# A change to a kernel

A Trainium2 kernel in raw Bass. Each change is traced through the code before it is run; then its result is given, and at the end why.

## The inputs

From the reference program:

~~~python
kernel_name = 'mk_conv_preact_d1_conv_nchw512_e91004'
_drawn_inputs = setup_inputs
def setup_inputs(seed: int = 0):
    np.random.seed(seed)
    _w = jnp.asarray
    def _rec_inputs():
        import jax
        import jax.numpy as jnp
        _gk = jax.random.key(seed)
        x = -7.109e-05 + 0.9999 * jax.random.normal(jax.random.fold_in(_gk, 1), (2, 512, 256, 256), jnp.float32)
        return x
    x = _rec_inputs()
    def _L0_conv_setup():
        import jax, jax.numpy as jnp
        import numpy as np
        B, C, H, W = (2, 512, 256, 256)
        EPS = 1e-05
        def _dwconv(x, k):
            return jax.lax.conv_general_dilated(x, k, window_strides=(1, 1), padding='VALID', dimension_numbers=('NCHW', 'OIHW', 'NCHW'), feature_group_count=x.shape[1])
        def _bn_relu(y, gamma, beta):
            m = jnp.mean(y, axis=(0, 2, 3), keepdims=True)
            v = jnp.var(y, axis=(0, 2, 3), keepdims=True)
            yn = (y - m) * jax.lax.rsqrt(v + EPS)
            return jax.nn.relu(yn * gamma.reshape(1, -1, 1, 1) + beta.reshape(1, -1, 1, 1))
        key = jax.random.key(seed)
        ks = jax.random.split(key, 11)
        inp = {'x': jax.random.normal(ks[0], (B, C, H, W), dtype=jnp.float32), 'w1': jax.random.normal(ks[1], (C, 1, H, 1), dtype=jnp.float32) * 0.05, 'w2': jax.random.normal(ks[2], (C, 1, 1, W), dtype=jnp.float32) * 0.05, 'g1': jax.random.uniform(ks[3], (C,), dtype=jnp.float32) + 0.5, 'b1': jax.random.normal(ks[4], (C,), dtype=jnp.float32) * 0.1, 'g2': jax.random.uniform(ks[5], (C,), dtype=jnp.float32) + 0.5, 'b2': jax.random.normal(ks[6], (C,), dtype=jnp.float32) * 0.1, 'lw1': jax.random.normal(ks[7], (2 * C, C), dtype=jnp.float32) * 0.02, 'lb1': jax.random.normal(ks[8], (2 * C,), dtype=jnp.float32) * 0.02, 'lw2': jax.random.normal(ks[9], (C, 2 * C), dtype=jnp.float32) * 0.02, 'lb2': jax.random.normal(ks[10], (C,), dtype=jnp.float32) * 0.02}
        return inp
    _L0_conv_all = _L0_conv_setup()
    _L0_conv_in = {k: v for k, v in _L0_conv_all.items() if k in ('w1', 'w2', 'g1', 'b1', 'g2', 'b2', 'lw1', 'lb1', 'lw2', 'lb2', )}
    del _L0_conv_all
    return {
        "x": x,
        "L0_conv_w1": _L0_conv_in["w1"],
        "L0_conv_w2": _L0_conv_in["w2"],
        "L0_conv_g1": _L0_conv_in["g1"],
        "L0_conv_b1": _L0_conv_in["b1"],
        "L0_conv_g2": _L0_conv_in["g2"],
        "L0_conv_b2": _L0_conv_in["b2"],
        "L0_conv_lw1": _L0_conv_in["lw1"],
        "L0_conv_lb1": _L0_conv_in["lb1"],
        "L0_conv_lw2": _L0_conv_in["lw2"],
        "L0_conv_lb2": _L0_conv_in["lb2"],
    }
def setup_inputs(seed=0):
    import zlib
    import numpy as np
    out = dict(_drawn_inputs(seed))
    spreads = {}
    factors = {'L0_conv_w1': 3.719,
     'L0_conv_w2': 181.262,
     'L0_conv_g1': 8.0,
     'L0_conv_b1': 17.115,
     'L0_conv_b2': 8.0,
     'L0_conv_lb1': 200.0,
     'L0_conv_lb2': 200.0,
     'L0_conv_g2': 8.0}
    for name, (base, spread) in spreads.items():
        noise = np.random.default_rng([zlib.crc32(name.encode()), seed]).standard_normal(out[name].shape)
        drawn = base * np.exp(spread * noise) if base else spread * noise
        out[name] = jnp.asarray(drawn.astype(out[name].dtype))
    for name, factor in factors.items():
        out[name] = (out[name] * factor).astype(out[name].dtype)
    return out
~~~

## The kernel

This version passes the check below. Parts that the changes do not touch are left out, as marked.

~~~python
import concourse.bass as bass
from concourse import mybir
from contextlib import ExitStack
P = 128
B, C, H, W = 2, 512, 256, 256
G = 32
CG = C // G
E = P // CG
JR = H // E
JH = JR // 2
UNITS = 2 * G
S = 9
HALF = JH * W
QG = 4
Q = G // QG
# ... lines 16 to 23 left out
DVE_ROWS = JH - POOL_ROWS
SET = 4
SETS = 4
LEFT = 32
FIRST = UNITS // 2
FG = G // 2
FQ = Q // 2
RING3 = 19
# ... lines 32 to 65 stand in the diff
    STORES[last_slot(_i)].append(("last", _i))
def landed(slot, key):
    return 16 * (LOADS[slot].index(key) + 1)
def written(slot, key):
    return 16 * (STORES[slot].index(key) + 1)
def conv_preact(nc, x, w1, w2, g1, b1, g2, b2, w2_rows, lw1, lb1, lw2, lb2, out):
# ... lines 72 to 75 left out
    AX = mybir.AxisListType
    x_v = x.rearrange("b (g c) (e j) w -> g (c e) b (j w)", c=CG, e=E)
    out_v = out.rearrange("b (g c) (e j) w -> g (c e) b (j w)", c=CG, e=E)
    with ExitStack() as ctx:
# ... lines 80 to 83 left out
        def sem(name):
            return ctx.enter_context(nc.semaphore(name))
        xs = sb("xs", [P, S, HALF])
        lw1_sb = xs[:, 3].rearrange("p (t o k) -> p t o k", t=CT, o=HT)
        lw2_sb = xs[:, 7].rearrange("p (o c) -> p o c", o=HT)
        taps = sb("taps", [P, 2, JR, 2 * CG])
# ... lines 90 to 107 left out
        row_mask = sb("row_mask", [P, 2])
# ... lines 109 to 121 left out
        y_part = sb("y_part", [P, 2, B * W])
        y_sum = sb("y_sum", [P, G, B])
        sq_sum = sb("sq_sum", [P, 2, G, B])
        nmean, var = sb("nmean", [P, QG * B + B]), sb("var", [P, QG * B + B])
        rstd_a = sb("rstd_a", [P, FQ, QG * B + B])
        nmr_a = sb("nmr_a", [P, FQ, QG * B + B])
        rstd_b = sb("rstd_b", [P, FG, 2 * B])
        nmr_b = sb("nmr_b", [P, FG, 2 * B])
# ... lines 130 to 141 left out
        prob_g = sb("prob_g", [P, G])
        scale = sb("scale", [P, B, G])
        shift = sb("shift", [P, B, G])
        ps_w2 = [pb("ps_w2_0"), pb("ps_w2_1")]
        ps_part = [pb("ps_part0"), pb("ps_part1")]
        ps_y1 = pb("ps_y1")
        ps_y2 = pb("ps_y2")
        ps_m = pb("ps_m")
        ps_l = pb("ps_l")
        x_loaded = [sem(f"x_loaded{s}") for s in range(S)]
        x_stored = [sem(f"x_stored{s}") for s in range(S)]
# ... lines 153 to 158 left out
        taps_ready = sem("taps_ready")
# ... lines 160 to 163 left out
        pe_read_x = sem("pe_read_x")
        rows_done = sem("rows_done")
        multiplied = sem("multiplied")
        added = sem("added")
        tree_done = sem("tree_done")
        squared = sem("squared")
        y2_done = sem("y2_done")
        part_copied = sem("part_copied")
        folded = sem("folded")
        y2_turned = sem("y2_turned")
        lw1_turned, lw1_copied = sem("lw1_turned"), sem("lw1_copied")
        mixed_ready, mixed_copied = sem("mixed_ready"), sem("mixed_copied")
        bias_done, bias_copied = sem("bias_done"), sem("bias_copied")
        moments_ready = sem("moments_ready")
        var_ready, rstd_ready = sem("var_ready"), sem("rstd_ready")
        off_ready, z_done = sem("off_ready"), sem("z_done")
        bn_ready, affine_ready, relu_done = sem("bn_ready"), sem("affine_ready"), sem("relu_done")
        dots_ready, logits_ready = sem("dots_ready"), sem("logits_ready")
        exp_asked, exp_done = sem("exp_asked"), sem("exp_done")
# ... lines 183 to 214 stand in the diff
                if n == 0 and s in (3, 7):
                    sp.wait_ge(mixed_copied, CT)
                    sp.wait_ge(bias_copied, 1)
                elif n:
                    before = LOADS[s][n - 1]
                    if before in STORES[s]:
                        sp.wait_ge(x_stored[s], written(s, before))
                    else:
                        free_of_statistics(before[1], before[2])
# ... lines 224 to 233 stand in the diff
            sp.dma_start(w1_sb[:], w1).then_inc(w1_loaded, 16)
            load(0, 1)
            load(1, 0)
            load(1, 1)
            sp.dma_start(w2_sb, w2).then_inc(w2_loaded, 16)
            for i, v in enumerate((g1, b1, g2, b2)):
                sp.dma_start(affine_in[:, i], v.unsqueeze(0).to_broadcast([GB, CG, G])).then_inc(small_loaded, 16)
            sp.dma_start(lb1_sb[:], lb1).then_inc(small_loaded, 16)
            sp.dma_start(bias[:], lb2).then_inc(small_loaded, 16)
            load(2, 0)
            load(2, 1)
            sp.dma_start(lw1_sb.rearrange("p (t b) o k -> p t b (o k)", b=B),
                         lw1.rearrange("(t p b) o -> p t b o", p=P, b=B)).then_inc(lw1_loaded, 16)
            sp.dma_start(lw2_sb, lw2.rearrange("(o p) c -> p o c", p=P)).then_inc(lw2_loaded, 16)
            for u in range(3, FIRST):
# ... lines 249 to 275 stand in the diff
        @block.gpsimd
        def _(pool):
            n = [0]
            def then_wait(ins):
                n[0] += 1
                ins.then_inc(pool_step, 1)
                pool.wait_ge(pool_step, n[0])
# ... lines 283 to 316 left out
            def tree_unit(u):
                g = u // 2
                for b in range(B):
# ... lines 320 to 328 left out
                    ).then_inc(multiplied, 1)
                for b in range(B):
                    pool.wait_ge(multiplied, 2 * u + b + 1)
# ... lines 332 to 339 left out
                for b in range(B):
                    pool.wait_ge(added, 4 * u + 2 + b + 1)
# ... lines 342 to 371 stand in the diff
                then_wait(nc.gpsimd.tensor_tensor(bn_rstd[:], bn_var[:], minus_half[:, 0:2], ALU.pow))
                if q:
                    pool.wait_ge(relu_done, 2 * q)
                then_wait(nc.gpsimd.tensor_tensor(bn_a[:], bn_rstd[:], affine[:, :, 0, q], ALU.mult))
                then_wait(nc.gpsimd.tensor_tensor(bn_m[:], bn_mv[:, :, 0], bn_a[:], ALU.mult))
# ... lines 377 to 393 left out
            for u in range(FIRST):
                tree_unit(u)
                setup(u)
                if u % 2 == 0 and u:
                    g = u // 2 + 1
                    pool.wait_ge(pe_read_x, 2 * (g - 1))
                    build(g)
                for q in range(FQ - 1):
                    if 2 * u == stage(q, 20):
                        group_factors(q)
                    if 2 * u == stage(q, 24):
                        channel_factors(q)
            group_factors(FQ - 1)
# ... lines 407 to 417 stand in the diff
            def spread_w2(g):
                if g >= 2:
                    pe.wait_ge(rows_done, SETS * 4 * (g - 1))
                    if g - 2 < FG:
                        pe.wait_ge(w2_copied, g - 1)
                nc.tensor.matmul(ps_w2[g % 2][:, 0:W], spread[:, g % GB, :], w2_c[:, g // GB, :],
                                 start=True, stop=True).then_inc(w2_ready, 1)
            def convolve(u):
                g, hf = u // 2, u % 2
                s = [slot_of(u, b) for b in range(B)]
                if hf == 0:
                    pe.wait_ge(taps_ready, g + 1)
                    if g >= 2:
                        pe.wait_ge(part_copied, 2 * (g - 1))
                for b in range(B):
                    pe.wait_ge(x_loaded[s[b]], landed(s[b], ("x", u, b)))
                for j in range(JH):
                    a = j % 4
# ... lines 436 to 441 stand in the diff
                q, a = g // QG, g % QG
                pe.wait_ge(part_copied, 2 * (g + 1))
                if a == 0 and q:
                    pe.wait_ge(z_done, 4 * q)
                    if q == FQ:
                        pe.wait_ge(prob_copied, 1)
                nc.tensor.matmul(ps_y1[32 * a:32 * a + 32, :], fold4[:], y_part[:, g % 2],
                                 start=True, stop=True).then_inc(folded, 1)
            def turn_rows(q):
                if q < FQ:
                    pe.wait_ge(y2_done, 2 * QG * (q + 1))
                else:
                    pe.wait_ge(rows_done, SETS * 4 * QG * (q + 1))
                if q:
                    pe.wait_ge(dots_ready, 2 * q)
                for e in range(E):
                    for a in range(QG):
                        last = nc.tensor.matmul(
                            ps_y2[32 * a:32 * a + 32, :].rearrange("p (b e j) -> p b e j", b=B, e=E)[:, :, e],
# ... lines 461 to 472 stand in the diff
                    pe.wait_ge(masks_summed, 1)
                    pe.wait_ge(filter_copied, 1)
# ... lines 475 to 494 stand in the diff
                    pe.wait_ge(lw1_copied, 2 * o)
                for t in range(CT):
                    last = nc.tensor.transpose(ps_m[:, t * P:(t + 1) * P], lw1_sb[:, t, o, :], ident[:])
                last.then_inc(lw1_turned, 1)
            def mix(t, os):
                if t and os[0] == 0:
                    pe.wait_ge(mixed_copied, t)
                for o in os:
                    last = nc.tensor.matmul(
                        ps_l[:], lw1_sb[:, t, o, :], lw2_sb[:, o, :], start=(o == 0), stop=(o == HT - 1))
                if os[-1] == HT - 1:
                    last.then_inc(mixed_ready, 1)
# ... lines 507 to 512 left out
            def add_logits(q):
                row, h = q // FQ, q % FQ // 2
                if q % FQ == 0:
                    pe.wait_ge(bias_copied, 1)
                    if row:
                        pe.wait_ge(exp_done, row)
                    nc.tensor.matmul(ps_l[0:1, :], one[:], bias[:], start=True, stop=False)
                pe.wait_ge(dots_ready, 2 * (q + 1))
                for b in range(B):
                    last = nc.tensor.matmul(ps_l[0:1, :], dots[:, q, b:b + 1], mixed[:, B * h + b, :],
                                            start=False, stop=(q % FQ == FQ - 1 and b == B - 1))
                if q % FQ == FQ - 1:
                    last.then_inc(logits_ready, 1)
            def spread_prob(row):
                pe.wait_ge(prob_ready, row + 1)
                for t in range(CT):
                    last = nc.tensor.matmul(ps_y1[:, t:t + 1], prob[:, t * P:(t + 1) * P], exp_sum[:],
                                            start=True, stop=True)
                last.then_inc(prob_turned, 1)
                pe.wait_ge(prob_copied, row + 1)
                nc.tensor.matmul(ps_m[:, 0:G], same[:], prob_m[:].rearrange("p l t -> p (l t)"),
                                 start=True, stop=True).then_inc(prob_spread, 1)
# ... lines 535 to 551 stand in the diff
                    pe.wait_ge(taps_summed, 1)
                    sums = tap_part[:].rearrange("p i (h d a) -> p i h d a", d=2, a=QG)
                    for d in range(2):
                        for a in range(QG):
                            last = nc.tensor.matmul(ps_m[32 * a:32 * a + 32, 8 * d:8 * d + 8], own2[:, d],
                                                    sums[:, :, :, d, a], start=True, stop=True)
                    last.then_inc(filter_sums, 1)
# ... lines 559 to 564 left out
                if 6 <= u <= 13:
                    if u == 6:
                        pe.wait_ge(lw2_loaded, 16)
                        pe.wait_ge(lw1_copied, 2 * HT)
# ... lines 569 to 589 stand in the diff
            def square(u, b):
# ... lines 591 to 597 stand in the diff
                act.wait_ge(w2_ready, g + 1)
                if g >= 2:
                    act.wait_ge(multiplied, 4 * (g - 1))
                nc.scalar.activation(w2_copy[:, g % 2], ps_w2[g % 2][:, 0:W], ACT.Identity
                                     ).then_inc(w2_copied, 1)
            def copy_parts(g):
                act.wait_ge(pe_read_x, 2 * (g + 1))
                if g >= 2:
                    act.wait_ge(folded, g - 1)
# ... lines 607 to 612 stand in the diff
                    nc.scalar.activation(
                        lw1_sb[:, :, o, :].rearrange("p t (a d c) -> p d t a c", d=2, a=QG)[:, d],
                        ps_m[:].rearrange("p (t d a c) -> p d t a c", t=CT, d=2, a=QG)[:, d], ACT.Identity
                    ).then_inc(lw1_copied, 1)
            def copy_mixed(t):
                act.wait_ge(mixed_ready, t + 1)
                nc.scalar.activation(mixed[:, t, :], ps_l[:], ACT.Identity).then_inc(mixed_copied, 1)
            def copy_bias():
# ... lines 621 to 628 stand in the diff
                if q:
                    act.wait_ge(dots_ready, 2 * q)
                if q == FQ:
                    act.wait_ge(prob_turned, 1)
                for i, y in enumerate((ps_y1, ps_y2)):
                    for b in range(B):
                        nc.scalar.activation(z[:, i, b * W:(b + 1) * W], y[:, b * W:(b + 1) * W], ACT.Identity,
                                             scale=r[:, b:b + 1], bias=off[:, i, b:b + 1]).then_inc(z_done, 1)
            def rectify(q):
                act.wait_ge(affine_ready, q + 1)
                for i, to in enumerate((z[:, 0], ps_y2[:])):
                    nc.scalar.activation(to, z[:, i], ACT.Relu, scale=bn_a[:, i:i + 1],
                                         bias=bn_b[:, i:i + 1]).then_inc(relu_done, 1)
# ... lines 642 to 645 left out
            def scaled_by_act(s, g, done, count):
                nc.scalar.activation(xs[:, s, :], xs[:, s, :], ACT.Identity,
                                     scale=scale[:, 0, g:g + 1], bias=shift[:, 0, g:g + 1]).then_inc(done, 1)
                act.wait_ge(done, count)
            def store(u, b, s):
                act.dma_start(out_v[u // 2, :, b, part_of(u)], xs[:, s, :]).then_inc(x_stored[s], 16)
            def rework(r):
                s = rework_slot(r)
# ... lines 654 to 662 stand in the diff
                    square(u, b)
                    if b == 0 and u % 2 == 0 and u:
                        copy_parts(u // 2 - 1)
                    if b == 0 and u % 2 and u // 2 + 1 < FG:
# ... lines 667 to 673 left out
                    for q in range(FQ - 1):
                        if 2 * u + b == stage(q, 23):
                            normalise(q)
                        if 2 * u + b == stage(q, 27):
                            rectify(q)
            copy_parts(FG - 1)
            normalise(FQ - 1)
            rectify(FQ - 1)
            exponential(0)
# ... lines 683 to 711 stand in the diff
                store(u, 1, last_slot(i))
        @block.vector
        def _(dve):
            n = [0]
            def then_wait(ins):
                n[0] += 1
                ins.then_inc(dve_step, 1)
                dve.wait_ge(dve_step, n[0])
            def setup(h):
                if h == 1:
                    dve.wait_ge(w1_loaded, 16)
                    dve.wait_ge(w2_loaded, 16)
                    for i, w in enumerate((w1_sb[:], w2_sb)):
                        last = nc.vector.tensor_reduce(tap_part[:, i], w, AX.X, ALU.add)
# ... lines 726 to 739 left out
            def multiply_rows(u, b):
# ... lines 741 to 749 left out
                rows = DVE_ROWS if u < FIRST else JH
                for first in range(0, rows, SET):
                    if sets[0] >= 2:
                        dve.wait_ge(rows_done, sets[0] - 1)
                    for j in range(first, min(first + SET, rows)):
                        row = (u % 2) * JH + j
                        last = nc.vector.scalar_tensor_tensor(
                            out=mul_junk[:, sets[0] % 2, j - first, :], in0=xs[:, s, j * W:(j + 1) * W], scalar=1.0, saturate=False,
                            in1=ps_w2[g % 2][:, 0:W], op0=ALU.mult, op1=ALU.mult,
                            accum_out=y2s[:, g % (2 * QG), b, row:row + 1])
                    last.then_inc(rows_done, 1)
                    sets[0] += 1
            def finish_rows(u):
                first = (u % 2) * JH + DVE_ROWS
                dve.wait_ge(tree_done, 2 * (u + 1))
# ... lines 765 to 774 stand in the diff
                then_wait(nc.vector.tensor_scalar(nmean[:, 0:width], ps_m[:, 0:width], -1.0, None, ALU.mult))
                then_wait(nc.vector.scalar_tensor_tensor(
                    out=var[:, 0:width], in0=ps_m[:, 0:width], scalar=1.0, in1=nmean[:, 0:width],
                    op0=ALU.mult, op1=ALU.mult))
                then_wait(nc.vector.tensor_tensor(ps_m[:, 64:64 + width], ps_m[:, width:2 * width], var[:, 0:width],
                                                  ALU.add))
                nc.vector.tensor_scalar(var[:, 0:width], ps_m[:, 64:64 + width], 0.0, EPS, ALU.max, ALU.add
                                        ).then_inc(var_ready, 1)
            def channel_moments(q):
                if q:
                    dve.wait_ge(affine_ready, q)
                for i in range(2):
                    dve.wait_ge(z_done, 4 * q + 2 * (i + 1))
                    last = nc.vector.bn_stats(bn_st[:, i], z[:, i])
                then_wait(last)
                for i in range(2):
                    last = nc.vector.bn_aggr(bn_mv[:, i], bn_st[:, i])
                last.then_inc(bn_ready, 1)
            def dot_products(q):
                dve.wait_ge(relu_done, 2 * (q + 1))
                for b in range(B):
                    nc.vector.scalar_tensor_tensor(
                        out=z[:, 1, b * W:(b + 1) * W], in0=z[:, 0, b * W:(b + 1) * W], scalar=1.0,
                        in1=ps_y2[:, b * W:(b + 1) * W], op0=ALU.mult, op1=ALU.mult,
                        accum_out=dots[:, q, b:b + 1]).then_inc(dots_ready, 1)
# ... lines 800 to 809 left out
            def coefficients_first_half(row):
# ... lines 811 to 813 left out
                for t in range(CT // 2):
                    nc.vector.tensor_tensor(views[0][:, t], facts[0][:, t], p_a[:, t], ALU.mult)
                    last = nc.vector.tensor_tensor(views[1][:, t], facts[1][:, t], p_a[:, t], ALU.mult)
                return last
            def coefficients_second_half(row):
                views = [t[:, row, FG:].rearrange("p (t l) -> p t l", l=GB) for t in (scale, shift)]
                facts = [t[:, :, row].rearrange("p (t l) -> p t l", l=GB) for t in (rstd_b, nmr_b)]
                nc.vector.tensor_tensor(views[0], facts[0], p_of_group[:, CT // 2:], ALU.mult)
                return nc.vector.tensor_tensor(views[1], facts[1], p_of_group[:, CT // 2:], ALU.mult)
            def scaled_by_dve(s, b, g):
# ... lines 824 to 837 stand in the diff
                    if b == 0 and u:
                        finish_rows(u - 1)
                    setup(2 * u + b)
                    for q in range(FQ - 1):
# ... lines 842 to 850 left out
            dot_products(FQ - 1)
            softmax(0)
            then_wait(coefficients_first_half(0))
            nc.vector.tensor_scalar(scale[:, 0, 0:FG], scale[:, 0, 0:FG], 1.0, None, ALU.add).then_inc(coefs_ready, 1)
# ... lines 855 to 881 stand in the diff
            then_wait(coefficients_second_half(1))
            then_wait(nc.vector.tensor_scalar(scale[:, 1], scale[:, 1], 1.0, None, ALU.add))
            for i, u in enumerate(LAST_ORDER):
                s = last_slot(i)
                if i >= HELD:
                    dve.wait_ge(x_loaded[s], landed(s, ("last", i)))
                scaled_by_dve(s, 1, u // 2).then_inc(scaled_last, 1)
def kernel(**inputs):
# ... lines 890 to 906 left out
    for name, v in laid.items():
        arrays[f"in_{name}"] = np.ascontiguousarray(v)
        args.append(nc.dram_tensor(f"in_{name}", v.shape, mybir.dt.from_np(v.dtype), kind="ExternalInput").ap())
# ... lines 910 to 913 left out
~~~

## The check

Each version is built for the chip and then run in the instruction-level simulator with its race detector on. The run must end, and the outputs must be finite and agree with the reference within bounds. A version can fail by a data race, a semaphore race, a deadlock, NaN or inf, wrong values, a read of memory that it has not written, or a refusal by the build. The simulator fills memory that was never written with NaN and refuses most reads of bytes that still belong to an earlier tile.

## Change 1, to the kernel above

~~~diff
--- before.py
+++ after.py
@@ -32,34 +32,39 @@
 KEPT = 4
 HELD = 5
 REWORK = FIRST - KEPT
-AHEAD = 3
-REWORK_AT = [u for u in range(FIRST + 1, UNITS - 4) if u not in (FIRST + 9, FIRST + 18)]
+REWORK_AT = list(range(FIRST + 1, UNITS - 6)) + [UNITS - 5, UNITS - 3]
+ACT_SCALES = G - 3
 LAST_ORDER = list(range(UNITS - HELD, UNITS)) + list(range(UNITS - HELD))
+def position(u, b):
+    return 2 * u + b if u < FIRST else 4 * (u // 2) + 2 * b + u % 2
+SEQUENCE = sorted(((u, b) for u in range(UNITS) for b in range(B)), key=lambda h: position(*h))
+def filters_before(u, b):
+    return u + 1 if u < FIRST else position(u, b) + 1 - FIRST
 def slot_of(u, b):
     if u < RING3:
         return u % 3 + 4 * b
     if u < FIRST:
         return u % 4 + 4 * b
     if b == 0:
-        return u % 4
-    return 8 if u == UNITS - 3 else 4 + u % 2 + 2 * (u >= UNITS - 2)
+        return (4, 5, 0, 1)[u % 4]
+    return {UNITS - 5: 2, UNITS - 2: 4, UNITS - 1: 5}.get(u, 6 + u % 2)
 def rework_slot(r):
-    return (8, 6, 7)[r % AHEAD]
+    return (8, 2, 3)[r % 3]
 def last_slot(i):
-    return (5, 4, 8, 6, 7, 0, 1, 2, 3)[i % S]
+    return (2, 6, 7, 4, 5, 3, 8, 0, 1)[i % S]
 LOADS = [[] for _ in range(S)]
 STORES = [[] for _ in range(S)]
-for _u in range(FIRST):
-    for _b in range(B):
-        LOADS[slot_of(_u, _b)].append(("x", _u, _b))
-for _u in range(FIRST, UNITS):
-    for _b in range(B):
-        LOADS[slot_of(_u, _b)].append(("x", _u, _b))
+for _u, _b in SEQUENCE[:2 * FIRST]:
+    LOADS[slot_of(_u, _b)].append(("x", _u, _b))
+for _u in range(FIRST - KEPT, FIRST):
+    STORES[slot_of(_u, 0)].append(("x", _u, 0))
 for _r in range(REWORK):
-    LOADS[rework_slot(_r)].insert(len(LOADS[rework_slot(_r)]) - 1, ("re", _r))
+    LOADS[rework_slot(_r)].append(("re", _r))
     STORES[rework_slot(_r)].append(("re", _r))
-for _u in range(FIRST - KEPT, UNITS):
-    STORES[slot_of(_u, 0)].append(("x", _u, 0))
+for _u, _b in SEQUENCE[2 * FIRST:]:
+    LOADS[slot_of(_u, _b)].append(("x", _u, _b))
+    if _b == 0:
+        STORES[slot_of(_u, 0)].append(("x", _u, 0))
 for _i in range(UNITS):
     if _i >= HELD:
         LOADS[last_slot(_i)].append(("last", _i))
@@ -183,32 +188,33 @@
         prob_ready, prob_turned, prob_copied, prob_spread, prob_taken = (
             sem(n) for n in ("prob_ready", "prob_turned", "prob_copied", "prob_spread", "prob_taken"))
         coefs_ready = sem("coefs_ready")
-        scaled_first, scaled_kept, reworked, scaled_last = (
-            sem(n) for n in ("scaled_first", "scaled_kept", "reworked", "scaled_last"))
+        scaled_kept = [sem("scaled_kept_dve"), sem("scaled_kept_act")]
+        scaled_first = [sem("scaled_first_dve"), sem("scaled_first_act")]
+        group_coefs, reworked, scaled_last = (sem(n) for n in ("group_coefs", "reworked", "scaled_last"))
         block = ctx.enter_context(nc.Block())
         def bc(ap, n):
             return ap.unsqueeze(len(ap.shape)).to_broadcast(list(ap.shape) + [n])
         def stage(q, n):
             return 16 * q + n
-        def batch_of(g):
-            return g // QG if g < FG else FQ + g - FG
-        def quad_of_batch(k):
-            if k < FQ:
-                return k
-            g = FG + k - FQ
-            if g == G - 1:
-                return Q - 1
-            return g // QG - 1 if g % QG == 0 and g > FG else None
+        def batch_of(g, b):
+            return g // QG if g < FG else FQ + 2 * (g - FG) + b
+        def group_of(k):
+            return (QG * k, None) if k < FQ else (FG + (k - FQ) // 2, (k - FQ) % 2)
+        def quad_of(k):
+            g, b = group_of(k)
+            return g // QG if k < FQ or (b and g % QG == QG - 1) else None
+        def width_of(k):
+            return QG * B + B if k < FQ else 1 if quad_of(k) is None else 1 + B
         def part_of(u):
             return slice((u % 2) * HALF, (u % 2 + 1) * HALF)
         @block.sync
         def _(sp):
             def free_of_statistics(u, b):
-                sp.wait_ge(rows_done, SETS * (2 * u + b + 1))
-                sp.wait_ge(squared, 2 * u + b + 1)
+                sp.wait_ge(rows_done, SETS * (position(u, b) + 1))
+                sp.wait_ge(squared, position(u, b) + 1)
                 if u < FIRST:
-                    sp.wait_ge(multiplied, 2 * u + b + 1)
-                sp.wait_ge(pe_read_x, u + 1)
+                    sp.wait_ge(multiplied, position(u, b) + 1)
+                sp.wait_ge(pe_read_x, filters_before(u, b))
             def load(u, b):
                 s = slot_of(u, b)
                 n = LOADS[s].index(("x", u, b))
@@ -224,10 +230,12 @@
                 sp.dma_start(xs[:, s, :], x_v[u // 2, :, b, part_of(u)]).then_inc(x_loaded[s], 16)
             def load_again(r):
                 s = rework_slot(r)
-                if r >= AHEAD:
-                    sp.wait_ge(x_stored[s], written(s, ("re", r - AHEAD)))
-                elif r:
-                    free_of_statistics(FIRST - 3 + r, 1)
+                n = LOADS[s].index(("re", r))
+                if n:
+                    before = LOADS[s][n - 1]
+                    if before[0] == "x":
+                        before = ("x", FIRST - KEPT + s, 0)
+                    sp.wait_ge(x_stored[s], written(s, before))
                 sp.dma_start(xs[:, s, :], x_v[r // 2, :, 0, part_of(r)]).then_inc(x_loaded[s], 16)
             sp.dma_start(w2_c[:], w2_rows.rearrange("(t p) w -> p t w", p=P)).then_inc(w2c_loaded, 16)
             load(0, 0)
@@ -249,27 +257,26 @@
                 for b in range(B):
                     load(u, b)
             load_again(0)
-            load(FIRST, 1)
-            load(FIRST + 1, 1)
-            load_again(1)
-            load_again(2)
+            for u, b in SEQUENCE[2 * FIRST:2 * FIRST + 4]:
+                load(u, b)
             for i in range(0, KEPT, 2):
                 u = FIRST - KEPT + i
-                sp.wait_ge(scaled_first, i // 2 + 1)
+                sp.wait_ge(scaled_kept[0], i // 2 + 1)
                 sp.dma_start(out_v[u // 2, :, 0, part_of(u)], xs[:, slot_of(u, 0), :]
                              ).then_inc(x_stored[slot_of(u, 0)], 16)
-            for u in range(FIRST, UNITS):
-                load(u, 0)
-                if u >= FIRST + 2:
-                    load(u, 1)
-                if u + 1 in REWORK_AT:
-                    load_again(AHEAD + REWORK_AT.index(u + 1))
+            load_again(1)
+            for g in range(FG + 1, G):
+                for b in range(B):
+                    for hf in range(2):
+                        load(2 * g + hf, b)
+                    if 2 * g + b in REWORK_AT:
+                        load_again(REWORK_AT.index(2 * g + b) + 1)
             for i in range(HELD, UNITS):
                 s, u = last_slot(i), LAST_ORDER[i]
-                if i < S:
-                    sp.wait_ge(x_stored[s], written(s, ("x", UNITS - S + i, 0)))
-                else:
-                    sp.wait_ge(x_stored[s], written(s, ("last", i - S)))
+                before = LOADS[s][LOADS[s].index(("last", i)) - 1]
+                if i >= S:
+                    before = ("last", i - S)
+                sp.wait_ge(x_stored[s], written(s, before))
                 sp.dma_start(xs[:, s, :], x_v[u // 2, :, 1, part_of(u)]).then_inc(x_loaded[s], 16)
             for s in range(S):
                 sp.wait_ge(x_stored[s], 16 * len(STORES[s]))
@@ -342,30 +349,25 @@
                     nc.gpsimd.tensor_tensor(tree[:, u % 2, b], prod[:, b, :, 0:32], prod[:, b, :, 32:64],
                                             ALU.add).then_inc(tree_done, 1)
             def group_factors(k):
-                q = quad_of_batch(k)
+                q, width = quad_of(k), width_of(k)
+                g, b = group_of(k)
                 if k < FQ:
-                    r, m, width = rstd_a[:, k], nmr_a[:, k], QG * B + B
+                    r, m = rstd_a[:, k], nmr_a[:, k]
                 else:
-                    r, m, width = rstd_b[:, k - FQ], nmr_b[:, k - FQ], (B if q is None else 2 * B)
+                    r, m = rstd_b[:, g - FG, b:], nmr_b[:, g - FG, b:]
                 pool.wait_ge(var_ready, k + 1)
                 def factors(cols):
                     then_wait(nc.gpsimd.tensor_tensor(r[:, cols], var[:, cols], minus_half[:, cols], ALU.pow))
                     return nc.gpsimd.tensor_tensor(m[:, cols], nmean[:, cols], r[:, cols], ALU.mult)
-                def offsets():
+                if q is not None:
+                    then_wait(factors(slice(width - B, width)))
                     if q:
                         pool.wait_ge(z_done, 4 * q)
                     nc.gpsimd.tensor_tensor(
                         off[:], m[:, width - B:width].unsqueeze(1).to_broadcast([P, 2, B]),
                         bc(tap_sum[:, q % 2, :, q // 2], B), ALU.mult).then_inc(off_ready, 1)
-                if k < FQ:
-                    then_wait(factors(slice(width - B, width)))
-                    offsets()
-                    factors(slice(0, width - B)).then_inc(rstd_ready, 1)
-                else:
-                    factors(slice(0, width)).then_inc(rstd_ready, 1)
-                    if q is not None:
-                        pool.wait_ge(rstd_ready, k + 1)
-                        offsets()
+                    width -= B
+                factors(slice(0, width)).then_inc(rstd_ready, 1)
             def channel_factors(q):
                 pool.wait_ge(bn_ready, q + 1)
                 then_wait(nc.gpsimd.tensor_tensor(bn_var[:], bn_mv[:, :, 1], eps[:], ALU.add))
@@ -407,11 +409,12 @@
             channel_factors(FQ - 1)
             for g in range(FG, G):
                 if g + 1 < G:
-                    pool.wait_ge(pe_read_x, 2 * g)
+                    pool.wait_ge(pe_read_x, filters_before(2 * g - 1, 1))
                     build(g + 1)
                 if g % QG == 2 and g // QG - 1 >= FQ:
                     channel_factors(g // QG - 1)
-                group_factors(batch_of(g))
+                for b in range(B):
+                    group_factors(batch_of(g, b))
             channel_factors(Q - 1)
         @block.tensor
         def _(pe):
@@ -436,6 +439,20 @@
                     last = nc.tensor.matmul(
                         ps_part[g % 2][32 * a:32 * a + 32, :], taps[:, g % 2, hf * JH + j, :],
                         xs[:, s[0]:s[1] + 1:s[1] - s[0], j * W:(j + 1) * W],
+                        start=(hf == 0 and j < 4), stop=(hf == 1 and j >= JH - 4))
+                last.then_inc(pe_read_x, 1)
+            def convolve_half(u, b):
+                g, hf, s = u // 2, u % 2, slot_of(u, b)
+                if hf == 0:
+                    if b == 0:
+                        pe.wait_ge(taps_ready, g + 1)
+                    pe.wait_ge(part_copied, 2 * g if g == FG else 2 * g - 1 + b)
+                pe.wait_ge(x_loaded[s], landed(s, ("x", u, b)))
+                for j in range(JH):
+                    a = j % 4
+                    last = nc.tensor.matmul(
+                        ps_part[b][32 * a:32 * a + 32, 0:W], taps[:, g % 2, hf * JH + j, :],
+                        xs[:, s, j * W:(j + 1) * W],
                         start=(hf == 0 and j < 4), stop=(hf == 1 and j >= JH - 4))
                 last.then_inc(pe_read_x, 1)
             def fold_parts(g):
@@ -461,12 +478,17 @@
                             sel[:, q % 2, e, :], y2s[:, (QG * q + a) % (2 * QG)], start=True, stop=True)
                 last.then_inc(y2_turned, 1)
             def moments(k):
-                q = quad_of_batch(k)
-                gs = slice(QG * k, QG * (k + 1)) if k < FQ else slice(FG + k - FQ, FG + k - FQ + 1)
-                n = B * (gs.stop - gs.start)
-                width = n if q is None else n + B
-                pe.wait_ge(squared, 4 * gs.stop)
-                pe.wait_ge(part_copied, 2 * gs.stop)
+                q, width = quad_of(k), width_of(k)
+                g, b = group_of(k)
+                if k < FQ:
+                    gs, bs, end = slice(g, g + QG), slice(0, B), g + QG
+                    pe.wait_ge(squared, 4 * end)
+                    pe.wait_ge(part_copied, 2 * end)
+                else:
+                    gs, bs = slice(g, g + 1), slice(b, b + 1)
+                    pe.wait_ge(squared, position(2 * g + 1, b) + 1)
+                    pe.wait_ge(part_copied, 2 * g + b + 1)
+                n = width if q is None else width - B
                 if k:
                     pe.wait_ge(var_ready, k)
                 if k == 0:
@@ -475,20 +497,20 @@
                     pe.wait_ge(lw1_copied, 2 * HT)
                 if k == FQ:
                     pe.wait_ge(prob_taken, 1)
-                d = (gs.start // QG) % 2
-                nc.tensor.matmul(ps_m[:, 0:n], row_mask[:, d:d + 1].to_broadcast([P, P]), y_sum[:, gs],
+                d = (g // QG) % 2
+                nc.tensor.matmul(ps_m[:, 0:n], row_mask[:, d:d + 1].to_broadcast([P, P]), y_sum[:, gs, bs],
                                  start=True, stop=True)
                 for hf in range(2):
                     last = nc.tensor.matmul(ps_m[:, width:width + n], share[:].to_broadcast([P, P]),
-                                            sq_sum[:, hf, gs], start=(hf == 0), stop=(hf == 1))
+                                            sq_sum[:, hf, gs, bs], start=(hf == 0), stop=(hf == 1))
                 if q is not None:
                     for a in range(QG):
-                        rows, g = slice(32 * a, 32 * a + 32), QG * q + a
+                        rows, ga = slice(32 * a, 32 * a + 32), QG * q + a
                         nc.tensor.matmul(ps_m[rows, n:width], row_mask[:, q % 2:q % 2 + 1].to_broadcast([P, 32]),
-                                         y_sum[:, g], start=True, stop=True)
+                                         y_sum[:, ga], start=True, stop=True)
                         for hf in range(2):
                             last = nc.tensor.matmul(ps_m[rows, width + n:2 * width], share[:].to_broadcast([P, 32]),
-                                                    sq_sum[:, hf, g], start=(hf == 0), stop=(hf == 1))
+                                                    sq_sum[:, hf, ga], start=(hf == 0), stop=(hf == 1))
                 last.then_inc(moments_ready, 1)
             def turn_lw1(o):
                 if o:
@@ -535,17 +557,17 @@
             def finish_row(row):
                 q = FQ * (row + 1) - 1
                 fold_parts(QG * (q + 1) - 1)
-                moments(batch_of(QG * (q + 1) - 1))
+                moments(batch_of(QG * (q + 1) - 1, 1))
                 turn_rows(q)
                 add_logits(q)
                 spread_prob(row)
             pe.wait_ge(w2c_loaded, 16)
             pe.wait_ge(masks_built, 1)
             spread_w2(0)
-            for u in range(UNITS):
+            for u in range(FIRST):
                 g, hf = u // 2, u % 2
                 convolve(u)
-                if hf == 0 and g + 1 < G:
+                if hf == 0:
                     spread_w2(g + 1)
                 if u == 1:
                     pe.wait_ge(masks_built, 2)
@@ -569,21 +591,36 @@
                     mix((u - 6) // 2, range(4 * ((u - 6) % 2), 4 * ((u - 6) % 2) + 4))
                 if u == 14:
                     biases()
-                if hf == 0 and g % QG == 3 and g >= 7 and g != FG + 3:
+                if hf == 0 and g % QG == 3 and g >= 7:
                     add_logits(g // QG - 1)
                 if hf == 0 and g % QG == 2:
                     fold_parts(g - 2)
                 if hf and g:
-                    if g % QG != 1 and g != FG:
+                    if g % QG != 1:
                         fold_parts(g - 1)
-                    if g >= FG and g < G - 1:
-                        moments(batch_of(g))
-                    if g % QG == 0 and g != FG:
+                    if g % QG == 0:
                         turn_rows(g // QG - 1)
-                        if g < FG:
-                            moments(batch_of(g - 1))
-                if u == FIRST - 1:
-                    finish_row(0)
+                        moments(batch_of(g - 1, 1))
+            finish_row(0)
+            for g in range(FG, G):
+                for b in range(B):
+                    for hf in range(2):
+                        convolve_half(2 * g + hf, b)
+                    if b == 0:
+                        if g + 1 < G:
+                            spread_w2(g + 1)
+                        moments(batch_of(g, 0))
+                        if g % QG == 3 and g > FG + 3:
+                            add_logits(g // QG - 1)
+                        if g % QG == 2:
+                            fold_parts(g - 2)
+                    else:
+                        if g % QG != 1 and g != FG:
+                            fold_parts(g - 1)
+                        if g < G - 1:
+                            moments(batch_of(g, 1))
+                        if g % QG == 0 and g != FG:
+                            turn_rows(g // QG - 1)
             finish_row(1)
         @block.scalar
         def _(act):
@@ -591,7 +628,7 @@
                 s = slot_of(u, b)
                 act.wait_ge(x_loaded[s], landed(s, ("x", u, b)))
                 if u or b:
-                    act.wait_ge(squared, 2 * u + b)
+                    act.wait_ge(squared, position(u, b))
                 nc.scalar.activation(sq_junk[:], xs[:, s, :], ACT.Square,
                                      accum_out=sq_sum[:, u % 2, u // 2, b:b + 1], saturate=False).then_inc(squared, 1)
             def copy_w2(g):
@@ -607,6 +644,12 @@
                 for b in range(B):
                     nc.scalar.activation(y_part[:, g % 2, b * W:(b + 1) * W], ps_part[g % 2][:, b * W:(b + 1) * W],
                                          ACT.Identity, accum_out=y_sum[:, g, b:b + 1]).then_inc(part_copied, 1)
+            def copy_part(g, b):
+                act.wait_ge(pe_read_x, filters_before(2 * g + 1, b))
+                if b == 0:
+                    act.wait_ge(folded, g - 1)
+                nc.scalar.activation(y_part[:, g % 2, b * W:(b + 1) * W], ps_part[b][:, 0:W],
+                                     ACT.Identity, accum_out=y_sum[:, g, b:b + 1]).then_inc(part_copied, 1)
             def copy_lw1(o):
                 act.wait_ge(lw1_turned, o + 1)
                 for d in range(2):
@@ -621,8 +664,7 @@
                 act.wait_ge(bias_done, 1)
                 nc.scalar.activation(bias[:], ps_l[0:1, :], ACT.Identity).then_inc(bias_copied, 1)
             def normalise(q):
-                r = rstd_a[:, q, QG * B:] if q < FQ else rstd_b[
-                    :, (QG * (q + 1) if q < Q - 1 else G - 1) - FG, B:2 * B]
+                r = rstd_a[:, q, QG * B:] if q < FQ else rstd_b[:, QG * (q + 1) - 1 - FG, B:2 * B]
                 act.wait_ge(off_ready, q + 1)
                 act.wait_ge(folded, QG * (q + 1))
                 act.wait_ge(y2_turned, q + 1)
@@ -654,9 +696,15 @@
                 act.wait_ge(x_loaded[s], landed(s, ("re", r)))
                 scaled_by_act(s, r // 2, reworked, r + 1)
                 store(r, 0, s)
-            def store_first(u):
-                act.wait_ge(scaled_first, u - FIRST + 1 + KEPT // 2)
-                store(u, 0, slot_of(u, 0))
+            def store_first(g):
+                act.wait_ge(scaled_first[0], 2 * (g - FG) + 1 if g < ACT_SCALES else ACT_SCALES - 2 * FG + g + 1)
+                store(2 * g, 0, slot_of(2 * g, 0))
+                if g < ACT_SCALES:
+                    act.wait_ge(scaled_first[0], 2 * (g - FG) + 2)
+                else:
+                    act.wait_ge(group_coefs, g - FG + 1)
+                    scaled_by_act(slot_of(2 * g + 1, 0), g, scaled_first[1], g - ACT_SCALES + 1)
+                store(2 * g + 1, 0, slot_of(2 * g + 1, 0))
             copy_w2(0)
             for u in range(FIRST):
                 for b in range(B):
@@ -683,29 +731,24 @@
             act.wait_ge(coefs_ready, 1)
             for i in range(1, KEPT, 2):
                 u = FIRST - KEPT + i
-                scaled_by_act(slot_of(u, 0), u // 2, scaled_kept, i // 2 + 1)
+                scaled_by_act(slot_of(u, 0), u // 2, scaled_kept[1], i // 2 + 1)
                 store(u, 0, slot_of(u, 0))
-            for r in range(AHEAD):
-                rework(r)
-            for u in range(FIRST, UNITS):
-                for b in range(B):
-                    square(u, b)
-                    if b == 0 and u % 2 == 0 and u > FIRST:
-                        store_first(u - 2)
-                        store_first(u - 1)
-                    if b == 0 and u in REWORK_AT:
-                        rework(AHEAD + REWORK_AT.index(u))
-                    if b and u % 2:
-                        copy_parts(u // 2)
-                    for q in range(FQ, Q - 1):
-                        if 2 * u + b == stage(q, 23):
-                            normalise(q)
-                        if 2 * u + b == stage(q, 27):
-                            rectify(q)
+            rework(0)
+            for u, b in SEQUENCE[2 * FIRST:]:
+                square(u, b)
+                if u % 2:
+                    copy_part(u // 2, b)
+                    if u - 1 + b in REWORK_AT:
+                        rework(REWORK_AT.index(u - 1 + b) + 1)
+                elif b:
+                    store_first(u // 2)
+                for q in range(FQ, Q - 1):
+                    if position(u, b) == stage(q, 23):
+                        normalise(q)
+                    if position(u, b) == stage(q, 27):
+                        rectify(q)
             normalise(Q - 1)
-            store_first(UNITS - 2)
             rectify(Q - 1)
-            store_first(UNITS - 1)
             exponential(1)
             for i, u in enumerate(LAST_ORDER):
                 act.wait_ge(scaled_last, i + 1)
@@ -765,10 +808,7 @@
                 nc.vector.tensor_reduce(y2s[:, u // 2 % (2 * QG), :, first:first + POOL_ROWS], tree[:, u % 2],
                                         AX.X, ALU.add).then_inc(y2_done, 1)
             def group_moments(k):
-                if k < FQ:
-                    width = QG * B + B
-                else:
-                    width = B if quad_of_batch(k) is None else 2 * B
+                width = width_of(k)
                 dve.wait_ge(moments_ready, k + 1)
                 if k:
                     dve.wait_ge(rstd_ready, k)
@@ -824,14 +864,15 @@
                 return nc.vector.tensor_scalar(xs[:, s, :], xs[:, s, :], scale[:, b, g:g + 1], shift[:, b, g:g + 1],
                                                ALU.mult, ALU.add)
             def coefficients_of_group(g):
-                dve.wait_ge(rstd_ready, batch_of(g) + 1)
+                dve.wait_ge(rstd_ready, batch_of(g, 0) + 1)
                 k = g - FG
                 nc.vector.tensor_scalar(scale[:, 0, g:g + 1], rstd_b[:, k, 0:1], prob_g[:, g:g + 1], 1.0,
                                         ALU.mult, ALU.add)
-                then_wait(nc.vector.tensor_scalar(shift[:, 0, g:g + 1], nmr_b[:, k, 0:1], prob_g[:, g:g + 1], None,
-                                                  ALU.mult))
+                nc.vector.tensor_scalar(shift[:, 0, g:g + 1], nmr_b[:, k, 0:1], prob_g[:, g:g + 1], None,
+                                        ALU.mult).then_inc(group_coefs, 1)
+                dve.wait_ge(group_coefs, k + 1)
             def scale_first(u):
-                scaled_by_dve(slot_of(u, 0), 0, u // 2).then_inc(scaled_first, 1)
+                scaled_by_dve(slot_of(u, 0), 0, u // 2).then_inc(scaled_first[0], 1)
             for u in range(FIRST):
                 for b in range(B):
                     multiply_rows(u, b)
@@ -855,27 +896,27 @@
             nc.vector.tensor_copy(prob_g[:].rearrange("p (t l) -> p t l", l=GB), p_of_group).then_inc(prob_taken, 1)
             dve.wait_ge(coefs_ready, 1)
             for i in range(0, KEPT, 2):
-                scale_first(FIRST - KEPT + i)
+                u = FIRST - KEPT + i
+                scaled_by_dve(slot_of(u, 0), 0, u // 2).then_inc(scaled_kept[0], 1)
             dve.wait_ge(prob_taken, 1)
-            for u in range(FIRST, UNITS):
-                for b in range(B):
-                    multiply_rows(u, b)
-                    if b and u % 2 and u < UNITS - 1:
-                        g = u // 2
-                        group_moments(batch_of(g))
-                        coefficients_of_group(g)
-                        scale_first(u - 1)
+            for u, b in SEQUENCE[2 * FIRST:]:
+                g = u // 2
+                multiply_rows(u, b)
+                if u % 2 == 0 and b == 0 and g > FG:
+                    group_moments(batch_of(g - 1, 1))
+                if u % 2 and b == 0:
+                    group_moments(batch_of(g, 0))
+                    coefficients_of_group(g)
+                    scale_first(u - 1)
+                    if g < ACT_SCALES:
                         scale_first(u)
-                    for q in range(FQ, Q - 1):
-                        if 2 * u + b == stage(q, 24):
-                            channel_moments(q)
-                        if 2 * u + b == stage(q, 28):
-                            dot_products(q)
-            group_moments(batch_of(G - 1))
-            coefficients_of_group(G - 1)
-            scale_first(UNITS - 2)
+                for q in range(FQ, Q - 1):
+                    if position(u, b) == stage(q, 24):
+                        channel_moments(q)
+                    if position(u, b) == stage(q, 28):
+                        dot_products(q)
+            group_moments(batch_of(G - 1, 1))
             channel_moments(Q - 1)
-            scale_first(UNITS - 1)
             dot_products(Q - 1)
             softmax(1)
             coefficients_first_half(1)
~~~

### Trace

1. Hunks in order.
   - Constants: `REWORK_AT`, `ACT_SCALES`=29, `position`, `SEQUENCE`, `filters_before`, new `slot_of`, `rework_slot`, `last_slot`, and the LOADS/STORES build order.
   - Semaphores `scaled_kept[2]`, `scaled_first[2]`, `group_coefs`; batch helpers `batch_of`, `group_of`, `quad_of`, `width_of`; `free_of_statistics` by position.
   - SP: `load_again`, the second-half load order, the last loads.
   - Pool: `group_factors`, `build` waits.
   - PE: `convolve_half` into `ps_part[b][:,0:W]`, `moments` per (g,b), second-half loop.
   - ACT: `copy_part`, `store_first`, loop. DVE: per-batch moments, `coefficients_of_group`, loop.

2. Position. For u=32: b0→64, b1→66; u=33: b0→65, b1→67. The sequence is (32,0),(33,0),(32,1),(33,1),(34,0)... `filters_before(33,1)`=67+1-32=36. PE increments `pe_read_x` 32 times in the first half, then once per half unit: after position 67, 32+4=36. It matches. For u=31, position(31,1)=63, and 32 is returned.

3. REWORK_AT = 33..57, 59, 61: 27 entries. REWORK = 32-4 = 28, and r=0 is issued alone. The loop tests 2g+b for g=17..31, values 34..63. Is 33 (g=16, b=1) reached? SP has `load_again(1)` printed before the g loop, and 33 has index 0, giving r=1. ACT at u=33, b=1: u-1+b=33, `rework(1)`. SP index of 34 is 1, r=2. Counts agree: r=0..27.

4. LOADS by slot, first half. u<19 uses u%3+4b, u 19..31 uses u%4+4b, so slots 0-3 for b0 and 4-7 for b1. Slot 8 has none. Kept units 28..31, b0, lie in slots 0,1,2,3. Final b1 loads 28..31 lie in 4,5,6,7. Rework slots are 8,2,3.
   Second half b0: g even, u%4=0,1 → 4,5; g odd → 0,1. b1: 6+u%2, that is 6,7, except (59,1)→2, (62,1)→4, (63,1)→5.
   Did lw1 in slot 3 and lw2 in slot 7 clash? Their first users are u=19 or later, and `n == 0 and s in (3, 7)` still guards them.

5. `load_again`. r=0: slot 8, n=0, no wait, the slot is fresh. r=1: slot 2; LOADS[2][n-1] is ("x",30,0), rewritten to ("x",28+2,0), in STORES[2] index 0, wait 16. r=2: slot 3, before ("x",31,0). r=3: slot 8, before ("re",0). r=4: slot 2, before ("re",1). Are slots 2 and 3 stored by then? ACT stores 29 and 31 (slots 1, 3) before `rework(0)`; SP stores 28 and 30 (slots 0, 2) before `load_again(1)`. Both closed.

6. (59,1) in slot 2. LOADS puts all "re" first, then ("x",59,1). Slot 2 reworks are r=1,4,...,25. Its load comes at g=29, b=1. r=25 has index 24 in REWORK_AT, value 57, issued at 2g+b=57, before g=29,b=1 at 59. r=26 (value 59) uses slot 3 and r=27 (value 61) uses slot 8. The load waits for x_stored[2] of ("re",25), which ACT does after square(57,0)... specifically u-1+b=57 gives u=57, b=1. That is position 4*28+2+1=115; load (59,1) is position 119. No cycle.

7. Second-half x loads. (32,0) slot 4: before is ("x",28,1), not in STORES, so `free_of_statistics(28,1)`. (33,0) slot 5: before (29,1). (32,1) slot 6: before (30,1). (33,1) slot 7: before (31,1). Four loads precede the kept stores. (34,0) slot 2*17%4=2 → 0: before ("x",28,0), in STORES[0], wait 16. (35,0) slot 1: before ("x",29,0). (34,1) slot 6: before (32,1), wait position 66: `rows_done` ≥ 4*67. DVE in the second half does JH=8 rows, SET 4, two sets; in the first half DVE_ROWS=8-POOL_ROWS.

8. Does SETS*(position+1) count correctly? SETS=4. JR=H/E=256/E; CG=16, E=8, JR=32, JH=16. Rows 16/4=4 sets. The first half needs the same 4 sets, as the old formula 4*(2u+b+1) already required, so DVE_ROWS gives four. `spread_w2(g)` waits `rows_done` 4*4*(g-1): called in the loop at g+1, requiring 16g sets, that is all of group g-1. PE then reaches it after b0 of g: no dependence on later work. ps_w2[(g+1)%2] was read by group g-1: closed.

9. Slot 4 second use: (36,0), before (32,0), in STORES[4] index 0. `store_first(16)` occurs after square(32,1), u%2==0 and b. Did the build order keep STORES[4] as x stores (32,0),(36,0)...? Yes, and no rework uses 4. (62,1) in slot 4: position 126; before is (60,0), stored. (60,0) is g=30, u%4=0 → 4; (62,0) u%4=2 → 0, (63,0) → 1. (63,1) slot 5: before (61,0). Store (60,0) is in `store_first(30)` after square(60,1), position 122. Fine. (61,1) slot 7 before (57,1): since (59,1) went to 2. (60,1) slot 6 before (58,1).

10. ACT's SBUF order within slots: `store_first(g)` waits DVE `scaled_first[0]`. DVE for g<29 increments twice: 2(g-16)+1. For g=29: 29-32+29+1=27; DVE total before is 13*2=26, then one: 27. g=31: 29. Matches. Scaled by ACT for g≥29 on slot of (2g+1,0): is DVE's multiply_rows(2g+1,0) finished reading? DVE emits multiply_rows(u,0), then group moments, then `group_coefs`; `group_coefs` follows many `then_wait` steps on DVE, later instructions than the last row read. In-order completion on DVE covers prior reads; `then_wait` in group_moments waits on a later instruction. PE's read of (2g+1,0): moments(g,0) waits `part_copied` ≥ 2g+1, copy_part(g,0) waits filters_before(2g+1,0), so PE has read both halves; the chain moments_ready → var_ready → rstd_ready → group_coefs carries it. Also ACT's own square of (2g+1,0) was before, same engine; ACT waits `squared` at position of the next square: square(2g,1) waits for position(2g,1)=4g+2, which is count through (2g+1,0). Closed. The DVE scale of (2g,0) has the same chain through squared in moments.

11. `group_coefs` increments once per g, and DVE waits k+1. The scale write precedes shift on DVE, with the wait on the later one; a FIFO engine. ACT at store_first reads scale[:,0,g], covered equally.

12. Does ACT meet a cycle? store_first(g) occurs after square(2g,1) and waits on DVE scale_first(2g+1), emitted after multiply_rows(2g+1,0). That needs moments(g,0), emitted by PE after convolve_half(2g+1,0), needing `part_copied` 2g+1 from ACT copy_part(g,0) after square(2g+1,0), before. `squared` ≥ position(2g+1,0)+1 = done. PE before moments: spread_w2(g+1) needs 16g sets, done. Moments waits var_ready k; DVE group_moments(g-1,1) is emitted after multiply_rows(2g,0). PE moments(g-1,1) at b=1 of g-1: needs copy_part(g-1,1), after square(2g-1,1). Pool group_factors sequential: build(g+1) waits filters_before(2g-1,1)=4(g-1)+3+1-32=4g-32... for g=16: u=31 <32 → 32. g=17: position(33,1)+1-32=36. Closed.

13. Does square(2g,1) depend on a load held up by store? (2g,1) goes to slot 6, waiting statistics of (2g-2,1), all earlier. SP order: load (2g,0) waits store_first(g-2), issued. `load_again` at 2g+b: r=2 at 34 (after (35,0)) needs store of 31; r=3 at 35 needs store of re 0; r=4 at 36 needs re 1, done at ACT position 67. Lag 3. Closed.

14. PE ps_part. First half uses ps_part[g%2] with both batches; convolve_half(32,0) writes ps_part[0], waits `part_copied` ≥ 2g=32: group 15 copied, groups 0..15. For b=1, g=16 also 32. For g=17 b0: 2g-1=33: copy (16,0). b1: 34. Correct. Accumulation: start for hf=0, j<4, one per 32-row quadrant. Fine. taps[g%2] is rebuilt by Pool after group g-1 is convolved, and `taps_ready` g+1 precedes b0. 

15. copy_part writes y_part[:,g%2], waits folded ≥ g-1 when b==0: folds 0..g-2. PE folds g-2 when? For g%4==2, fold_parts(g-2) and fold_parts(g-1) are in group g; otherwise fold g-1 in group g's b=1, except at g%4==1 and at g=16. For g=18, copy_part(18,0) needs folded 17, so fold(16). PE: g=17 b=1 skips since g%4==1. Fold(16) is in g=18, b==0 branch, but after `moments(batch_of(18, 0))`. moments(18,0) waits `part_copied` ≥ 37, which is copy_part(18,0). copy_part(18,0) waits folded ≥ 17.

16. Are 17 folds issued earlier? Folds 0..15: loop g=16 b=1 is skipped (`g != FG`), finish_row(0) did 15, total 16. In g=17: 17%4==1, skipped. So folded stands at 16 when PE reaches moments(18,0). PE waits for part_copied 37; ACT waits for folded 17; the fold stands behind moments in PE program order. Recheck of part_copied: groups 0..17 give 36, so 2*18+0+1=37 needs copy (18,0). The cycle is closed. Could the first-half loop show otherwise? There, fold_parts(g-2) at hf==0 precedes the copy need and moments comes at g%4==0. In the second half nothing else increments `folded`.

17. Recheck copy_part: `act.wait_ge(folded, g - 1)` with g=18 is 17, under `if b == 0`. fold_parts(16) has its own waits `part_copied` ≥ 34 and z_done, a=0, q=4: z_done 16 and prob_copied 1; irrelevant to position. PE is an in-order queue for semaphore waits, so the fold cannot overtake.

18. Remaining: last loads. last_slot(5)=3: before is ("re",26), stored. last_slot(6)=8: ("re",27). Slots 0 and 1: (62,0), (63,0). HELD slots 2,6,7,4,5 hold (59..63,1). These agree. Rank: the wait cycle at group 18 involves no timing, so it is met on every schedule. The forecast is that ACT stops in copy_part(18,0), PE in moments(18,0), and DVE and Pool starve behind them.

Verdict before the run: it deadlocks (chance of passing: 4 in 100).

### Result

The version deadlocked.

~~~text
DeadlockException: Deadlock detected!
simulate(): machine quiescent with 18 timeline(s) still parked — deadlock:
  core 0 I-1566: parked on SemWait { wait: SyncWait { sync_type: semaphore, id: 151, ant_name: Some("var_ready"), wait_mode: sem_ge_imm, wait_value: Some(9), wait_reg: None }, receive_overhead_ns: 35 }
  core 0 I-3008: parked on SemWait { wait: SyncWait { sync_type: semaphore, id: 141, ant_name: Some("part_copied"), wait_mode: sem_ge_imm, wait_value: Some(37), wait_reg: None }, receive_overhead_ns: 12 }
  core 0 I-422: parked on SemWait { wait: SyncWait { sync_type: semaphore, id: 135, ant_name: Some("rows_done"), wait_mode: sem_ge_imm, wait_value: Some(300), wait_reg: None }, receive_overhead_ns: 0 }
[cut]
~~~

## Trying a fix

Step 16 found this cycle. `part_copied` 37 is PE in `moments(batch_of(18, 0))`; Pool's `var_ready` 9 is that batch, k=8, starved behind it; SP's `rows_done` 300 belongs to unit (36,1). The message is cut. `fold_parts(g - 2)` must precede `moments`, at groups 18, 22, 26 and 30.

~~~diff
--- before.py
+++ after.py
@@ -610,9 +610,9 @@
                         if g + 1 < G:
                             spread_w2(g + 1)
+                        if g % QG == 2:
+                            fold_parts(g - 2)
                         moments(batch_of(g, 0))
                         if g % QG == 3 and g > FG + 3:
                             add_logits(g // QG - 1)
-                        if g % QG == 2:
-                            fold_parts(g - 2)
                     else:
                         if g % QG != 1 and g != FG:
~~~

At group 18 the fold of group 16 raises `folded` to 17 before PE asks for 37. The moved fold now holds `moments` behind `z_done`: at group 22 it needs 20, from `normalise(4)` at position 87, whose own fold and `turn_rows(4)` stand in group 20. Groups 26 and 30 repeat this, so no new cycle appears. A later fault in left-out lines or in the slot bookkeeping, hidden until now, remains the main risk. Chance of passing: 82 in 100.

The patched version passed the check.

The run confirms that the patched order ends, passes the race detector and agrees with the reference; the patched version was not run on a chip. The patch cures the fault: it moves an existing call and keeps the per-batch moments. It gives up no overlap: at groups 18, 22, 26 and 30 `moments(g, 0)` needs `copy_part(g, 0)`, which needs `fold_parts(g - 2)` and with it that fold's `z_done` wait, in either order. The one hunk is the whole patch.

## Why change 1 failed

A wait can be met only if no instruction that supplies it depends on something issued later on the waiting engine. The rule comes from the code, by semaphore counts along one engine's program order. Before the change the loop issued `fold_parts(g - 2)` at `hf == 0` and `moments` only at `hf`, so every fold that `copy_parts(g)` asked for stood ahead. A chip would hang too; the Trainium skill's page "Debugging Trainium Hangs" names unsatisfiable semaphore waits as a cause.

The trace in hindsight. The forecast before the run was right, by the true cause. Steps 15 and 16 decided it.

False steps:
- Step 7, "JH=8 rows, SET 4, two sets": E=8, JR=32, JH=16, so four sets, and `DVE_ROWS` is 16 less `POOL_ROWS`, not 8 less. Step 8 corrects the sizes.
- Step 12 answers its question about an ACT cycle with "before" and "done", leaving out `folded`: at g=18 `copy_part` cannot issue. Steps 15 and 16 correct it.
- Step 13, "(2g,1) goes to slot 6": at g=31 the unit (62,1) goes to slot 4 and waits for the store of (60,0), as steps 4 and 9 have it.
- Step 14, "taps[g%2] is rebuilt by Pool after group g-1 is convolved": the build that waits for group g-1 is `build(g + 1)`, so the taps of group g wait for group g-2.
- Step 16, "In the second half nothing else increments `folded`": `fold_parts(g - 1)` in the `else` branch and the fold in `finish_row(1)` do as well. What holds is that none of them comes before `moments(18, 0)`, so the verdict stands.

Steps 10 and 11 rest partly on in-order completion on DVE. The first run stops at group 18, so it tests them at most for groups 16 and 17 and never reaches ACT's own scaling from group 29 on. The patched version keeps those lines and passes the race detector. No second fault showed.

To carry over. When a wait is tightened from whole groups to half groups, list for each new wait value the instruction that supplies it and every wait before that instruction, then check that none needs something issued later on the waiting engine. Run this at the groups where a modulo condition defers work, here `g % QG == 2`.
